# A change to a kernel

A Trainium2 kernel in raw Bass. Each change is traced through the code before it is run; then its result is given, and at the end why.

## The kernel

This version passes the check below. Parts that the changes do not touch are left out, as marked.

~~~python
from contextlib import ExitStack
import concourse.bass as bass
from concourse import mybir
F32, I32, U32, BF16 = mybir.dt.float32, mybir.dt.int32, mybir.dt.uint32, mybir.dt.bfloat16
ALU, ACT, AX = mybir.AluOpType, mybir.ActivationFunctionType, mybir.AxisListType
P = 128
EPS = 1e-5
WIN = 128
GT = 4
GE = GT * P
EA_GROUPS = 4
EA_SLOTS = 2
M_SLOTS = 7
M2_SLOTS = 4
HALF = GE // 2
NODE_SLOTS = 3
ROW_SLOTS = 4
SMALLEST = 1e-20
ZERO_COLS = 1024
def ceil_div(a, b):
    return -(-a // b)
def build(nc, x, src_main, src_tail, dst_main, dst_tail, dst, ea_main, ea_tail, W1, b1, g1, be1, W2, b2, g2, be2, W3, b3, out):
    N, NF = x.shape
    EF, E = ea_tail.shape[0], dst.shape[0]
    L = W1.shape[1]
    D2 = W2.shape[0]
    assert NF == P and L == 2 * P and D2 == NF + L + 1
    KC = D2 // P
    GF = E // GE
    TAIL = E - GF * GE
    assert 0 < TAIL <= P and src_main.shape[1] == GF * GT and 2 * EF == P
    NG = GF + 1
    TCOLS = GF * GT + 1
    BN_ = 4 * P
    EW = max(TCOLS, 3 * BN_)
    NH = ceil_div(N, P)
    NPAD = max(N + WIN, NH * P, 9600)
    NB = ceil_div(N, BN_)
    XC = 5
    XL = 2
    NXL = ceil_div(NB, XL)
    NXC = ceil_div(NB, XC)
    GC = ceil_div(NG, P)
    EAU = ceil_div(GF, EA_GROUPS)
    ODD_BANK = 4 * (NB % 2)
    assert NH <= P and KC == 3 and NB >= 2
    JOBS = [(b, c) for b in range(NB) for c in range(KC + 1)]
    RANGE, TURN, SEND, BACK = 1, 3, 5, 9
# ... lines 49 to 51 left out
    def block_nodes(b):
        return min(BN_, N - b * BN_)
    def tiles_of(b):
        return [(t, b * BN_ + t * P, min(P, N - b * BN_ - t * P)) for t in range(ceil_div(block_nodes(b), P))]
    def tiles(g):
        return GT if g < GF else 1
    def rows(g):
        return P if g < GF else TAIL
    P1_d = nc.dram_tensor("P1_d", (N, L), F32, kind="Internal").ap()
    m_d = nc.dram_tensor("m_d", (NG, P, GT * L), F32, kind="Internal").ap()
    range_d = nc.dram_tensor("range_d", (2 * GC, P), F32, kind="Internal").ap()
    cnt_d = nc.dram_tensor("cnt_d", (2, NH, P), F32, kind="Internal").ap()
    early_d = nc.dram_tensor("early_d", (KC, P, N), F32, kind="Internal").ap()
    with ExitStack() as ctx:
        def sb(name, shape, dt=F32):
            return ctx.enter_context(nc.sbuf_tensor(name, shape, dt))
        def sem(name):
            return ctx.enter_context(nc.semaphore(name))
        sums = sb("sums", [P, 2, NPAD])
        area = sb("area", [P, max(N, 12288)])
# ... lines 72 to 74 left out
        def early(cols, parts=P):
            a = taken[0]
            taken[0] += cols
            assert taken[0] <= 2 * NPAD
            return flat[0:parts, a:a + cols]
        grp = early(GC * GE)
        grp_f = grp[:, 0:GC * GE].rearrange("p (c e) -> p c e", c=GC)
        grp_i = grp[:, 0:GC * GE].bitcast(I32).rearrange("p (c e) -> p c e", c=GC)
        hT = [flat[:, BN_ * b:BN_ * b + BN_] for b in range(NB)]
        h_row = [early(BN_).rearrange("p (t f) -> p t f", t=4) for i in range(ROW_SLOTS)]
        p1_s = [area[:, 1024 * i:1024 * i + 1024].rearrange("p (t f) -> p t f", t=4) for i in range(ROW_SLOTS)]
        m_s = [area[:, 1024 * i:1024 * i + 1024] for i in range(M_SLOTS)]
# ... lines 87 to 90 left out
        edges = sb("edges", [P, 4 * EW])
        idx = edges[:, 0:TCOLS].bitcast(I32)
        dst_f = edges[:, EW:EW + TCOLS]
# ... lines 94 to 99 left out
        part = [slots[:, 4 + 2 * i:6 + 2 * i, :] for i in range(2)]
        x_n = [slots[:, i, :].rearrange("p (t f) -> p t f", t=4) for i in range(NODE_SLOTS)]
        o_n = [slots[:, 3 + i, :].rearrange("p (t f) -> p t f", t=4) for i in range(NODE_SLOTS)]
        at = 6144
        MEAN, EX2, VAR, SD, RS, A, C, INV, NEGT = range(9)
        bn_row = area[:, at:at + 9 * L].rearrange("p (s f) -> p s f", f=L)
        at += 9 * L
        sel = area[:, at:at + 4 * GT * WIN].rearrange("p (s k w) -> p s k w", s=4, k=GT)
        at += 4 * GT * WIN
        dist = area[:, at:at + 2 * GT * WIN].rearrange("p (s k w) -> p s k w", s=2, k=GT)
        assert at + 2 * GT * WIN <= 12288
        ident = sb("ident", [P, P])
        iota = sb("iota", [P, P])
        iota_b = sb("iota_b", [P, P], BF16)
        ones = sb("ones", [P, P])
# ... lines 115 to 134 left out
        rng = sb("rng", [P, 2 * GC])
        rngT = sb("rngT", [2 * GC, P])
        base_bc = early(GC * P)
        rng_row = early(2 * GC * P, 1)
        base_i = sb("base_i", [1, GC * P], I32)
        wide = sb("wide", [1, 1])
        wide_i = sb("wide_i", [1, 1], I32)
        hot_hi = sb("hot_hi", [P, 2, GT, P], BF16)
# ... lines 143 to 147 left out
        T = sb("T", [P, L])
# ... lines 149 to 155 left out
        psum = ctx.enter_context(nc.psum_tensor("psum", [P, 8, 512], F32))
        ps_m = [psum[:, 2 * i:2 * i + 2, :].rearrange("p a b -> p (a b)") for i in range(2)]
        ps_tot, ps_cnt, ps_col = psum[:, 4, :], psum[:, 5, :], psum[:, 7, :]
        ps_sum, ps_sq = psum[:, 0, :], psum[:, 2, :]
        ps_seg = [psum[:, i, 0:2 * WIN] for i in range(3)]
        ps_job = psum[:, 7, :]
        s_const = sem("s_const")
        s_w1 = sem("s_w1")
# ... lines 164 to 167 left out
        s_grp = sem("s_grp")
# ... lines 169 to 179 left out
        s_p1w = [sem(f"s_p1w{i}") for i in range(ROW_SLOTS)]
        s_rng, s_rngT, s_rngs, s_rngw, s_rngl = (sem(n) for n in ("s_rng", "s_rngT", "s_rngs", "s_rngw", "s_rngl"))
        s_flag = sem("s_flag")
        s_gat = [[sem(f"s_gat{i}_{k}") for k in range(GT)] for i in range(M_SLOTS)]
        s_ea = [sem(f"s_ea{i}") for i in range(EA_SLOTS)]
        s_eam = sem("s_eam")
        s_m = sem("s_m")
# ... lines 187 to 190 left out
        s_pick, s_tot, s_fin = sem("s_pick"), sem("s_tot"), sem("s_fin")
# ... lines 192 to 201 left out
        s_cntw = sem("s_cntw")
        s_ml = [sem(f"s_ml{i}") for i in range(M2_SLOTS)]
        s_r = sem("s_r")
        s_sel = sem("s_sel")
        s_dist = sem("s_dist")
        s_seg = sem("s_seg")
        s_add = sem("s_add")
        s_B = sem("s_B")
        fb_free, fb_ld, fb_m, fb_e, fb_s, fb_pe, fb_add, fb_wc = (
# ... lines 211 to 231 left out
        def row_tiles_dma(eng, dram, sbuf, b, to_sbuf, done):
            n = block_nodes(b)
            full = n // P
            parts = []
            if full:
                parts.append((dram[b * BN_:b * BN_ + full * P, :].rearrange("(t p) f -> p t f", p=P), sbuf[:, 0:full, :]))
            if n % P:
                parts.append((dram[b * BN_ + full * P:b * BN_ + n, :], sbuf[0:n % P, full, :]))
            for d, s in parts:
                eng.dma_start(s if to_sbuf else d, d if to_sbuf else s).then_inc(done, 16)
            return len(parts)
        def row_parts(b):
            n = block_nodes(b)
            return (1 if n // P else 0) + (1 if n % P else 0)
        def space_of_windows_free(eng):
            eng.wait_ge(s_job, len(JOBS))
            for q in (KC * NB - 2, KC * NB - 1):
                eng.wait_ge(s_jobw[q % 2], 16 * (q // 2 + 1))
        def full_and_rest(b):
            tl = tiles_of(b)
            full = sum(1 for q in tl if q[2] == P)
            return ([(0, full, P)] if full else []) + [(q[0], 1, q[2]) for q in tl if q[2] < P]
        def slot_count(b, per, slots=2):
            return 16 * sum(per(i) for i in range(b % slots, b + 1, slots))
        def table_written(eng):
            for b in range(max(0, NB - ROW_SLOTS), NB):
                eng.wait_ge(s_p1w[b % ROW_SLOTS], slot_count(b, row_parts, ROW_SLOTS))
# ... lines 259 to 261 left out
        def _(sp):
# ... lines 263 to 276 left out
            def load_indices():
                sp.wait_ge(s_ei0, 3)
                sp.dma_start(idx[:, 0:TCOLS - 1], src_main).then_inc(s_ei, 16)
                sp.dma_start(idx[0:TAIL, TCOLS - 1:], src_tail).then_inc(s_ei, 16)
                sp.dma_start(dst_hi_i[:, 0:TCOLS - 1], dst_main).then_inc(s_ei, 16)
                sp.dma_start(dst_hi_i[0:TAIL, TCOLS - 1:], dst_tail).then_inc(s_ei, 16)
                for c in range(GC):
                    n = min(P, GF - c * P)
                    sp.dma_start(grp_i[0:n, c, :], dst[c * GE * P:(c * P + n) * GE].rearrange("(g e) -> g e", e=GE)).then_inc(s_grp, 16)
                sp.dma_start(grp_i[GF % P:GF % P + 1, GF // P, :], dst[E - GE:E].rearrange("(g e) -> g e", g=1)).then_inc(s_grp, 16)
            def load_ea(u):
                if u >= EA_SLOTS:
                    sp.wait_ge(s_eam, EA_GROUPS * (u - EA_SLOTS + 1))
                a = u * EA_GROUPS * HALF
                n = min(EA_GROUPS * HALF, GF * HALF - a)
                sp.dma_start(ea_s[u % EA_SLOTS][:, 0:n], ea_main[:, a:a + n]).then_inc(s_ea[u % EA_SLOTS], 16)
# ... lines 293 to 301 left out
            def store_part(j):
                b, c = JOBS[j]
                if c == KC:
                    return
                n, q = block_nodes(b), KC * b + c
                sp.wait_ge(s_jobs, j + 1)
                sp.dma_start(early_d[c, :, b * BN_:b * BN_ + n], part_s[q % 2][:, 0:n]).then_inc(s_jobw[q % 2], 16)
# ... lines 309 to 331 left out
            with sp.If_eq(flag, 0):
                for g in range(NG):
                    if g >= M2_SLOTS:
                        sp.wait_ge(s_seg, g - M2_SLOTS + 1)
                    r, w = rows(g), tiles(g) * L
                    sp.dma_start(m_s[g % M2_SLOTS][0:r, 0:w], m_d[g, 0:r, 0:w]).then_inc(s_ml[g % M2_SLOTS], 16)
            with sp.Else():
                with sp.Fori(0, GF) as g:
                    sp.wait_ge(fb_free, g + 1)
                    sp.dma_start(m_s[0], m_d[bass.ds(g, 1), :, :].rearrange("g p w -> p (g w)")).then_inc(fb_ld, 16)
                sp.wait_ge(fb_free, GF + 1)
                sp.dma_start(m_s[0][0:TAIL, 0:L], m_d[GF, 0:TAIL, 0:L]).then_inc(fb_ld, 16)
            sp.wait_ge(s_cntw, 16)
            flat_cnt = cnt_d.rearrange("a h p -> a (h p)")
            def load_counts(b):
                n, c0 = block_nodes(b), b * BN_
                for a, d in ((0, cnt_bc), (1, inv_bc)):
                    sp.dma_start(d[b % 2][:, 0:n], flat_cnt[a, c0:c0 + n].partition_broadcast(P)).then_inc(s_cl[b % 2], 16)
            def load_third_plane(b):
                c0, z = b * BN_, min(N, (b + XC) * BN_)
                sp.dma_start(area[:, c0:z], early_d[2, :, c0:z]).then_inc(s_third[b // XC], 16)
# ... lines 353 to 376 left out
        def _(pool):
# ... lines 378 to 391 left out
            with nc.allow_non_contiguous_dma(reason="a few hundred parameters, once"):
                for v, c in ((g2, g2c), (be2, be2c), (b2, b2c), (W2[NF, :], W2bc)):
                    pool.dma_start(c[:, 0:KC], v[0:KC * P].rearrange("(c p) -> p c", p=P)).then_inc(s_wp, 16)
                    pool.dma_start(c[:, KC:], v[KC * P:].partition_broadcast(P)).then_inc(s_wp, 16)
            pool.memset(pick[:, :, :], 0.0).then_inc(s_pick, 1)
            pool.wait_ge(s_pick, 1)
            for i in range(4):
                pool.memset(pick[32 * i:32 * i + 1, i // 2, :], 1.0).then_inc(s_pick, 1)
            pool.wait_ge(s_ei, 64)
            table_written(pool)
            for g in range(NG):
# ... lines 403 to 406 left out
                for k in range(tiles(g)):
                    pool.indirect_dma_start(
                        out=m_s[s][0:r, k * L:(k + 1) * L], out_offset=None, in_=P1_d,
                        in_offset=bass.IndirectOffsetOnAxis(ap=idx[0:r, GT * g + k:GT * g + k + 1].bitcast(U32), axis=0),
                    ).then_inc(s_gat[s][k], 16)
            pool.wait_ge(s_cnts, 1)
            pool.dma_start(cnt_d.rearrange("a h p -> h a p"), cnt_s[:, :, :]).then_inc(s_cntw, 16)
            for b in range(NB):
                n, c0 = block_nodes(b), b * BN_
                pool.wait_ge(s_n00, b + 1)
                v = sums[:, :, c0:c0 + n]
                pool.tensor_tensor(v, v, inv_bc[b % 2][:, 0:n].unsqueeze(1).to_broadcast([P, 2, n]), ALU.mult).then_inc(s_n0, 1)
            for b in range(NB):
                pool.wait_ge(s_o, b + 1)
# ... lines 421 to 424 left out
        def _(act):
            act.wait_ge(s_const, 7)
            def chunk_tiles(c):
                return 4 * XL * c, min(4 * NB, 4 * XL * (c + 1))
            def ln_sqrt(c):
                a, z = chunk_tiles(c)
                act.wait_ge(s_lnmv, c + 1)
                act.activation(ln_r[:, a:z], ln_mv[:, a:z, 1], ACT.Sqrt, bias=eps[:, 0:1]).then_inc(s_lnsd, 1)
            def h_rows(b):
                if b >= ROW_SLOTS:
                    act.wait_ge(s_hT, b - ROW_SLOTS + 1)
                for t, a, r in tiles_of(b):
                    i = 4 * b + t
                    ins = act.activation(h_row[b % ROW_SLOTS][0:r, t, :], x_all[0:r, i, :], ACT.Relu,
                                         bias=ln_b[0:r, i:i + 1], scale=ln_r[0:r, i:i + 1])
                ins.then_inc(s_h, 1)
            def hT_copy(b):
                n = block_nodes(b)
                act.wait_ge(s_hT, b + 1)
                act.activation(hT[b][:, 0:n], psum[:, 6 + b % 2, 0:n], ACT.Copy).then_inc(s_hTs, 1)
# ... lines 445 to 477 left out
            act.wait_ge(s_var, 1)
            act.activation(bn_row[:, SD, :], bn_row[:, VAR, :], ACT.Sqrt, bias=eps[:, 0:1]).then_inc(s_sd, 1)
            space_of_windows_free(act)
            flag = act.alloc_register("wide_act")
            act.wait_ge(s_flag, 1)
            act.load(flag, wide_i[0:1, 0:1])
            with act.If_eq(flag, 0):
                for g in range(NG):
                    r, nt = rows(g), tiles(g)
                    if g >= 2:
                        act.wait_ge(s_sel, g - 1)
                    for k in range(max(1, nt - 1)):
                        ins = act.activation(dist[0:r, g % 2, k, :], iota[0:r, 0:WIN], ACT.Abs,
                                             bias=dst_f[0:r, GT * g + k:GT * g + k + 1])
                    ins.then_inc(s_dist, 1)
                    act.wait_ge(s_dist, g + 1)
                    if g >= 4:
                        act.wait_ge(s_seg, g - 3)
                    na = max(1, nt - 1)
                    act.activation(sel[0:r, g % 4, 0:na, :], dist[0:r, g % 2, 0:na, :], ACT.Relu,
                                   bias=ones[0:r, 0:1], scale=-1.0).then_inc(s_sel, 1)
            with act.Else():
                pass
            act.wait_ge(s_v2, 1)
            act.activation(bn2[:, 0, :], bn2_mv[:, :, 1], ACT.Sqrt, bias=eps[:, 0:1]).then_inc(s_sd2, 1)
            act.wait_ge(s_c2, 1)
            for b in range(NB):
# ... lines 505 to 513 left out
        def _(dve):
            steps = [0]
            def step(ins):
                steps[0] += 1
                ins.then_inc(s_v, 1)
                dve.wait_ge(s_v, steps[0])
            dve.wait_ge(s_const, 7)
            def ln_stats(c):
                lo, hi = c * XL, min(NB, c * XL + XL)
                dve.wait_ge(s_x[c], 16 * x_parts[c])
                tl = [(4 * b + t, r) for b in range(lo, hi) for t, _, r in tiles_of(b)]
                for i, r in tl:
                    ins = dve.bn_stats(ln_st[0:r, i, :], x_all[0:r, i, :])
                step(ins)
                for i, r in tl:
                    ins = dve.bn_aggr(ln_mv[0:r, i, :], ln_st[0:r, i, :])
                ins.then_inc(s_lnmv, 1)
            def ln_scale(c):
                a, z = 4 * XL * c, min(4 * NB, 4 * XL * (c + 1))
                dve.wait_ge(s_lnsd, c + 1)
                step(dve.reciprocal(ln_r[:, a:z], ln_r[:, a:z]))
                dve.scalar_tensor_tensor(ln_b[:, a:z], ln_mv[:, a:z, 0], -1.0, ln_r[:, a:z],
                                         ALU.mult, ALU.mult).then_inc(s_lnr, 1)
# ... lines 537 to 564 left out
            def split_destinations():
                dve.wait_ge(s_ei, 64)
                dve.tensor_copy(dst_f[:, :], dst_hi_i[:, :])
                step(dve.tensor_scalar(dst_lo_i[:, :], dst_hi_i[:, :], P - 1, None, ALU.bitwise_and))
                step(dve.tensor_scalar(dst_hi_i[:, :], dst_hi_i[:, :], P.bit_length() - 1, None,
                                       ALU.logical_shift_right))
                dve.tensor_copy(dst_hi, dst_hi_i[:, :])
                step(dve.tensor_copy(dst_lo, dst_lo_i[:, :]))
            def group_destinations():
                dve.wait_ge(s_grp, 16 * (GC + 1))
                step(dve.tensor_copy(grp_f, grp_i))
            def group_range():
                step(dve.tensor_reduce(rng[:, 0:GC], grp_f, AX.X, ALU.min))
                step(dve.tensor_reduce(rng[:, GC:], grp_f, AX.X, ALU.max))
                dve.tensor_tensor(rng[:, GC:], rng[:, GC:], rng[:, 0:GC], ALU.subtract).then_inc(s_rng, 1)
            def node_bias():
                dve.wait_ge(s_w, 16 * W_LOADS)
                dve.wait_ge(s_wp, 16 * COLUMN_LOADS)
                dve.scalar_tensor_tensor(b2c[:, :], W2bc[:, :], bcol[:, 0:1], b2c[:, :], ALU.mult, ALU.add).then_inc(s_sgn, 1)
# ... lines 584 to 601 left out
            def turned_ranges():
                dve.wait_ge(s_rngT, 1)
                dve.tensor_copy(rngT[:, :], psum[0:2 * GC, 7, 0:P]).then_inc(s_rngs, 1)
            def windows_of_groups():
                dve.wait_ge(s_rngl, 32)
                dve.tensor_copy(base_i[:, :], rng_row[:, 0:GC * P])
                step(dve.tensor_reduce(wide[:, :], rng_row[:, GC * P:], AX.X, ALU.max))
                step(dve.tensor_scalar(wide[:, :], wide[:, :], float(WIN), None, ALU.is_ge))
                dve.tensor_copy(wide_i[:, :], wide[:, :])
                dve.tensor_tensor(dst_f[:, TCOLS - 1:], base_bc[:, GF:GF + 1], dst_f[:, TCOLS - 1:], ALU.subtract)
                main = dst_f[:, 0:GF * GT].rearrange("p (g k) -> p g k", k=GT)
                dve.tensor_tensor(main, base_bc[:, 0:GF].unsqueeze(2).to_broadcast([P, GF, GT]), main,
                                  ALU.subtract).then_inc(s_flag, 1)
            ranges = {RANGE: group_destinations, RANGE + 1: group_range, TURN + 1: turned_ranges,
                      BACK: windows_of_groups}
            def one_hot(g):
                if g >= 2:
                    dve.wait_ge(s_cnt, g - 1)
                r = rows(g)
                for k in range(tiles(g)):
                    j = GT * g + k
                    dve.tensor_scalar(hot_hi[0:r, g % 2, k, 0:NH], iota_b[0:r, 0:NH], dst_hi[0:r, j:j + 1], None, ALU.is_equal)
                    ins = dve.tensor_scalar(hot_lo[0:r, g % 2, k, :], iota_b[0:r, :], dst_lo[0:r, j:j + 1], None, ALU.is_equal)
                ins.then_inc(s_hot, 1)
# ... lines 626 to 628 left out
            for g in range(NG):
# ... lines 630 to 635 left out
                    b = zero_block[g]
                    dve.wait_ge(s_job, (KC + 1) * (b + 1))
                    dve.memset(hT[b], 0.0)
                for k in range(tiles(g)):
                    dve.wait_ge(s_gat[s][k], 16 * (g // M_SLOTS + 1))
                dve.wait_ge(s_eam, g + 1)
                dve.tensor_tensor(m_s[s][0:r, 0:w], ps_m[g % 2][0:r, 0:w], m_s[s][0:r, 0:w], ALU.add).then_inc(s_m, 1)
                if g + 1 < NG:
                    one_hot(g + 1)
# ... lines 645 to 677 left out
            space_of_windows_free(dve)
            flag = dve.alloc_register("wide_dve")
            dve.load(flag, wide_i[0:1, 0:1])
            def clip(r, nt, slot):
                v = m_s[slot][0:r, 0:nt * L].rearrange("p (k f) -> p k f", f=L)
                return dve.tensor_tensor(v, v, T[0:r, :].unsqueeze(1).to_broadcast([r, nt, L]), ALU.max)
            with dve.If_eq(flag, 0):
                def add_window(g):
                    at = dve.value_load(base_i[0:1, g:g + 1], min_val=0, max_val=N - 1)
                    dve.wait_ge(s_seg, g + 1)
                    if g:
                        dve.wait_ge(s_add, g)
                    win = sums[:, :, bass.ds(at, WIN)]
                    dve.tensor_tensor(win, win, ps_seg[g % 3].rearrange("p (h w) -> p h w", h=2),
                                      ALU.add).then_inc(s_add, 1)
                for g in range(NG):
                    s = g % M2_SLOTS
                    if g < GF:
                        if g >= 4:
                            dve.wait_ge(s_seg, g - 3)
                        dve.tensor_scalar(sel[:, g % 4, GT - 1, :], iota[:, :], dst_f[:, GT * g + GT - 1:GT * g + GT],
                                          0.0, ALU.add, ALU.is_equal)
                    dve.wait_ge(s_ml[s], 16 * (g // M2_SLOTS + 1))
                    clip(rows(g), tiles(g), s).then_inc(s_r, 1)
                    if g >= 2:
                        add_window(g - 2)
                add_window(NG - 2)
                add_window(NG - 1)
                dve.wait_ge(s_add, NG)
                dve.memset(fb_t[:, :], 0.0).then_inc(s_B, 1)
            with dve.Else():
                def group(g, r, nt, first):
                    dve.wait_ge(fb_ld, (g + 1) * 16)
                    clip(r, nt, 0).then_inc(fb_m, 1)
                    if first is None:
                        dve.tensor_copy(fb_hi[0:r, 0:nt], dst_hi[0:r, TCOLS - 1:]).then_inc(fb_m, 1)
                        dve.tensor_copy(fb_lo[0:r, 0:nt], dst_lo[0:r, TCOLS - 1:]).then_inc(fb_m, 1)
                    else:
                        dve.tensor_copy(fb_hi[:, :], dst_hi[:, bass.ds(g * GT, GT)]).then_inc(fb_m, 1)
                        dve.tensor_copy(fb_lo[:, :], dst_lo[:, bass.ds(g * GT, GT)]).then_inc(fb_m, 1)
                    dve.memset(fb_w[:, :], 0.0).then_inc(fb_m, 1)
                    dve.wait_ge(fb_m, (g + 1) * 4)
                    dve.tensor_copy(fb_t[:, :], fb_w[:, :])
                    with dve.Fori(0, NH) as w:
                        i = g * NH + w
                        dve.tensor_scalar(fb_eq[0:r, 0:nt], fb_hi[0:r, 0:nt], fb_w[0:r, 0:1], None,
                                          ALU.is_equal).then_inc(fb_e, 1)
                        dve.wait_ge(fb_e, i + 1)
                        for k in range(nt):
                            ins = dve.tensor_scalar(fb_sel[0:r, k, :], iota[0:r, :], fb_lo[0:r, k:k + 1],
                                                    fb_eq[0:r, k:k + 1], ALU.is_equal, ALU.mult)
                        ins.then_inc(fb_s, 1)
                        dve.tensor_scalar(fb_w[:, :], fb_w[:, :], 1.0, None, ALU.add).then_inc(fb_wc, 1)
                        dve.wait_ge(fb_wc, i + 1)
                        dve.wait_ge(fb_pe, i + 1)
                        win = sums[:, :, bass.ds(w * P, P)]
                        dve.tensor_tensor(win, win, psum[:, 0, 0:2 * P].rearrange("p (h w) -> p h w", h=2),
                                          ALU.add).then_inc(fb_add, 1)
                        dve.wait_ge(fb_add, i + 1)
                    dve.memset(fb_t[:, :], 0.0).then_inc(fb_free, 1)
# ... lines 738 to 749 left out
            def centre(b):
                n, c0 = block_nodes(b), b * BN_
                dve.wait_ge(s_cl[b % 2], 32 * (b // 2 + 1))
                for h in range(2):
                    v = sums[:, h, c0:c0 + n]
                    ins = dve.scalar_tensor_tensor(v, cnt_bc[b % 2][:, 0:n], negt_col[:, h:h + 1], v, ALU.mult, ALU.add)
                ins.then_inc(s_n00, 1)
            def pre(b):
                n, c0, bank = block_nodes(b), b * BN_, 4 * (b % 2)
                dve.wait_ge(s_n1, b + 1)
                dve.wait_ge(s_third[b // XC], 16)
                dve.wait_ge(s_pl[b % 2], 16 * (b // 2 + 1))
                for t0, m, r in full_and_rest(b):
                    v = odd[0:r, 4 * b + t0:4 * b + t0 + m]
                    dve.tensor_tensor(v, v, psum[0:r, bank + KC, t0:t0 + m], ALU.add).then_inc(s_oadd, 1)
                for c, early in enumerate((part[b % 2][:, 0, 0:n], part[b % 2][:, 1, 0:n], area[:, c0:c0 + n])):
                    ins = dve.tensor_tensor(plane[c][:, c0:c0 + n], psum[:, bank + c, 0:n], early, ALU.add)
                ins.then_inc(s_n1s, 1)
            def statistics(b):
                n, c0 = block_nodes(b), b * BN_
                dve.wait_ge(s_n1s, b + 1)
                for c in range(KC):
                    ins = dve.bn_stats(bn2_st[:, c, b, :], plane[c][:, c0:c0 + n])
                ins.then_inc(s_bst, 1)
            def odd_sums():
                dve.wait_ge(s_oadd, sum(len(full_and_rest(b)) for b in range(NB)))
                step(dve.tensor_tensor(odd_sq[:, :], odd[:, :], odd[:, :], ALU.mult))
                dve.tensor_reduce(odd_sum[:, 0:1], odd[:, :], AX.X, ALU.add)
                dve.tensor_reduce(odd_sum[:, 1:2], odd_sq[:, :], AX.X, ALU.add).then_inc(s_odd, 1)
# ... lines 779 to 824 left out
        def _(pe):
            pe.wait_ge(s_const, 7)
            pe.wait_ge(s_sgn, 1)
            def turn(b):
                pe.wait_ge(s_h, b + 1)
                if b >= 2:
                    pe.wait_ge(s_hTs, b - 1)
                for t, _, r in tiles_of(b):
                    ins = pe.transpose(psum[:, 6 + b % 2, t * P:t * P + r], h_row[b % ROW_SLOTS][0:r, t, :], ident[0:r, 0:r])
                ins.then_inc(s_hT, 1)
            def table(b):
                pe.wait_ge(s_hTs, b + 1)
                if b >= 2:
                    pe.wait_ge(s_p1, b - 1)
                for t, _, r in tiles_of(b):
                    ins = pe.matmul(ps_m[b % 2][0:r, t * L:(t + 1) * L], hT[b][:, t * P:t * P + r], W1a[:, :],
                                    start=True, stop=True)
                ins.then_inc(s_p1m, 1)
# ... lines 843 to 861 left out
            def early_part(j):
                b, c = JOBS[j]
                pe.wait_ge(s_jobs, j)
                pe.wait_ge(s_rngs, 1)
                if c < KC:
                    n = block_nodes(b)
                    ins = pe.matmul(ps_job[:, 0:n], W2s[:, 0, c * P:(c + 1) * P], hT[b][:, 0:n], start=True, stop=True)
                else:
                    for t, _, r in tiles_of(b):
                        ins = pe.matmul(ps_job[0:r, t:t + 1], hT[b][:, t * P:t * P + r], W2s[:, 0, KC * P:],
                                        start=True, stop=True)
                ins.then_inc(s_job, 1)
# ... lines 874 to 914 left out
            def window(nt, r, slot, sel_k, width, bank_ap, done):
                for k in range(nt):
                    for h in range(2):
                        ins = pe.matmul(bank_ap[:, h * width:(h + 1) * width],
                                        m_s[slot][0:r, k * L + h * P:k * L + (h + 1) * P], sel_k(k)[0:r, :],
                                        start=(k == 0 and h == 0), stop=(k == nt - 1), skip_group_check=True)
                ins.then_inc(done, 1)
            flag = pe.alloc_register("wide_pe")
            pe.wait_ge(s_flag, 1)
            pe.load(flag, wide_i[0:1, 0:1])
            with pe.If_eq(flag, 0):
                for g in range(NG):
                    pe.wait_ge(s_r, g + 1)
                    pe.wait_ge(s_sel, g + 1)
                    if g >= 3:
                        pe.wait_ge(s_add, g - 2)
                    window(tiles(g), rows(g), g % M2_SLOTS, lambda k, g=g: sel[:, g % 4, k, :], WIN, ps_seg[g % 3], s_seg)
            with pe.Else():
                with pe.Fori(0, GF) as g:
                    with pe.Fori(0, NH) as w:
# ... lines 935 to 966 left out
def kernel(x, src, dst, edge_attr_64, L0_gnn_u, L0_gnn_W1, L0_gnn_b1, L0_gnn_g1, L0_gnn_be1, L0_gnn_W2,
# ... lines 968 to 970 left out
    from concourse.bass_utils import run_bass_kernel_spmd
    src, dst = np.asarray(src), np.asarray(dst)
    full = src.shape[0] // GE * GE
    def columns(v):
        return np.ascontiguousarray(v[:full].reshape(-1, P).T), np.ascontiguousarray(v[full:].reshape(-1, 1))
    src_main, src_tail = columns(src)
    dst_main, dst_tail = columns(dst)
    ea = np.asarray(edge_attr_64)
    f = ea.shape[1]
    ea_main = ea[:full].reshape(full // GE, 2, HALF, f).transpose(1, 3, 0, 2).reshape(2 * f, full // 2)
    ea_tail = ea[full:].T
    arrays = {
        "x": x, "src_main": src_main, "src_tail": src_tail, "dst_main": dst_main, "dst_tail": dst_tail, "dst": dst,
# ... lines 984 to 989 left out
    aps = {k: nc.dram_tensor(f"in_{k}", v.shape, mybir.dt.from_np(v.dtype), kind="ExternalInput").ap()
           for k, v in arrays.items()}
    o = nc.dram_tensor("out", arrays["x"].shape, F32, kind="ExternalOutput").ap()
# ... lines 993 to 996 left out
~~~

## The check

Each version is built for the chip and then run in the instruction-level simulator with its race detector on. The run must end, and the outputs must be finite and agree with the reference within bounds. A version can fail by a data race, a semaphore race, a deadlock, NaN or inf, wrong values, a read of memory that it has not written, or a refusal by the build. The simulator fills memory that was never written with NaN and refuses most reads of bytes that still belong to an earlier tile.

## Change 1, to the kernel above

~~~diff
--- before.py
+++ after.py
@@ -11,7 +11,10 @@
 EA_GROUPS = 4
 EA_SLOTS = 2
 M_SLOTS = 7
-M2_SLOTS = 4
+M2_SLOTS = 9
+SG = 3
+SPAN = 32
+EB = SG * P
 HALF = GE // 2
 NODE_SLOTS = 3
 ROW_SLOTS = 4
@@ -40,7 +43,10 @@
     XL = 2
     NXL = ceil_div(NB, XL)
     NXC = ceil_div(NB, XC)
-    GC = ceil_div(NG, P)
+    FULL_S = GF // SG
+    NS = FULL_S + 1
+    assert GF == SG * FULL_S + 1 and GT * SPAN == P
+    GC = ceil_div(GT * NS, P)
     EAU = ceil_div(GF, EA_GROUPS)
     ODD_BANK = 4 * (NB % 2)
     assert NH <= P and KC == 3 and NB >= 2
@@ -53,6 +59,8 @@
         return min(BN_, N - b * BN_)
     def tiles_of(b):
         return [(t, b * BN_ + t * P, min(P, N - b * BN_ - t * P)) for t in range(ceil_div(block_nodes(b), P))]
+    def groups_of(s):
+        return range(s * SG, min(NG, (s + 1) * SG))
     def tiles(g):
         return GT if g < GF else 1
     def rows(g):
@@ -77,9 +85,9 @@
             taken[0] += cols
             assert taken[0] <= 2 * NPAD
             return flat[0:parts, a:a + cols]
-        grp = early(GC * GE)
-        grp_f = grp[:, 0:GC * GE].rearrange("p (c e) -> p c e", c=GC)
-        grp_i = grp[:, 0:GC * GE].bitcast(I32).rearrange("p (c e) -> p c e", c=GC)
+        grp = early(GC * EB)
+        grp_f = grp[:, 0:GC * EB].rearrange("p (c e) -> p c e", c=GC)
+        grp_i = grp[:, 0:GC * EB].bitcast(I32).rearrange("p (c e) -> p c e", c=GC)
         hT = [flat[:, BN_ * b:BN_ * b + BN_] for b in range(NB)]
         h_row = [early(BN_).rearrange("p (t f) -> p t f", t=4) for i in range(ROW_SLOTS)]
         p1_s = [area[:, 1024 * i:1024 * i + 1024].rearrange("p (t f) -> p t f", t=4) for i in range(ROW_SLOTS)]
@@ -100,14 +108,20 @@
         part = [slots[:, 4 + 2 * i:6 + 2 * i, :] for i in range(2)]
         x_n = [slots[:, i, :].rearrange("p (t f) -> p t f", t=4) for i in range(NODE_SLOTS)]
         o_n = [slots[:, 3 + i, :].rearrange("p (t f) -> p t f", t=4) for i in range(NODE_SLOTS)]
-        at = 6144
-        MEAN, EX2, VAR, SD, RS, A, C, INV, NEGT = range(9)
-        bn_row = area[:, at:at + 9 * L].rearrange("p (s f) -> p s f", f=L)
-        at += 9 * L
-        sel = area[:, at:at + 4 * GT * WIN].rearrange("p (s k w) -> p s k w", s=4, k=GT)
-        at += 4 * GT * WIN
-        dist = area[:, at:at + 2 * GT * WIN].rearrange("p (s k w) -> p s k w", s=2, k=GT)
-        assert at + 2 * GT * WIN <= 12288
+        MEAN, EX2, VAR, SD, RS, A = range(6)
+        C, INV, NEGT = EX2, VAR, SD
+        assert 6 * L <= EW
+        bn_row = edges[:, 0:6 * L].rearrange("p (s f) -> p s f", f=L)
+        m2_s = [area[:, 1024 * i:1024 * i + 1024] for i in range(M2_SLOTS)]
+        at = 1024 * M2_SLOTS
+        sel = area[:, at:at + 3 * SG * P].rearrange("p (s t w) -> p s t w", s=3, w=SPAN)
+        at += 3 * SG * P
+        place = area[:, at:at + 3 * WIN].rearrange("p (s w) -> p s w", s=3)
+        at += 3 * WIN
+        dist = area[:, at:at + 2 * WIN].rearrange("p (s w) -> p s w", s=2)
+        at += 2 * WIN
+        slot_s = area[:, at:at + 3 * L].rearrange("p (s f) -> p s f", s=3)
+        assert at + 3 * L <= 12288
         ident = sb("ident", [P, P])
         iota = sb("iota", [P, P])
         iota_b = sb("iota_b", [P, P], BF16)
@@ -135,8 +149,12 @@
         rng = sb("rng", [P, 2 * GC])
         rngT = sb("rngT", [2 * GC, P])
         base_bc = early(GC * P)
+        win_bc = early(NS)
         rng_row = early(2 * GC * P, 1)
-        base_i = sb("base_i", [1, GC * P], I32)
+        win_row = early(3 * NS + 4, 1)
+        slot_no = sb("slot_no", [P, 1])
+        off_n = sb("off_n", [P, NS])
+        base_i = sb("base_i", [1, NS], I32)
         wide = sb("wide", [1, 1])
         wide_i = sb("wide_i", [1, 1], I32)
         hot_hi = sb("hot_hi", [P, 2, GT, P], BF16)
@@ -157,7 +175,8 @@
         ps_m = [psum[:, 2 * i:2 * i + 2, :].rearrange("p a b -> p (a b)") for i in range(2)]
         ps_tot, ps_cnt, ps_col = psum[:, 4, :], psum[:, 5, :], psum[:, 7, :]
         ps_sum, ps_sq = psum[:, 0, :], psum[:, 2, :]
-        ps_seg = [psum[:, i, 0:2 * WIN] for i in range(3)]
+        ps_slot = [psum[:, i, 0:L] for i in range(3)]
+        ps_seg = [psum[:, 3 + i, 0:2 * WIN] for i in range(3)]
         ps_job = psum[:, 7, :]
         s_const = sem("s_const")
         s_w1 = sem("s_w1")
@@ -202,8 +221,12 @@
         s_cntw = sem("s_cntw")
         s_ml = [sem(f"s_ml{i}") for i in range(M2_SLOTS)]
         s_r = sem("s_r")
+        s_slotno = sem("s_slotno")
         s_sel = sem("s_sel")
         s_dist = sem("s_dist")
+        s_place = sem("s_place")
+        s_l1 = sem("s_l1")
+        s_slot = sem("s_slot")
         s_seg = sem("s_seg")
         s_add = sem("s_add")
         s_B = sem("s_B")
@@ -281,9 +304,14 @@
                 sp.dma_start(dst_hi_i[:, 0:TCOLS - 1], dst_main).then_inc(s_ei, 16)
                 sp.dma_start(dst_hi_i[0:TAIL, TCOLS - 1:], dst_tail).then_inc(s_ei, 16)
                 for c in range(GC):
-                    n = min(P, GF - c * P)
-                    sp.dma_start(grp_i[0:n, c, :], dst[c * GE * P:(c * P + n) * GE].rearrange("(g e) -> g e", e=GE)).then_inc(s_grp, 16)
-                sp.dma_start(grp_i[GF % P:GF % P + 1, GF // P, :], dst[E - GE:E].rearrange("(g e) -> g e", g=1)).then_inc(s_grp, 16)
+                    n = min(P, GT * FULL_S - c * P)
+                    if n > 0:
+                        sp.dma_start(grp_i[0:n, c, :], dst[c * EB * P:(c * P + n) * EB].rearrange("(g e) -> g e", e=EB)).then_inc(s_grp, 16)
+                for k in range(GT):
+                    row = GT * FULL_S + k
+                    end = E if k == GT - 1 else FULL_S * SG * GE + (k + 1) * P
+                    sp.dma_start(grp_i[row % P:row % P + 1, row // P, :],
+                                 dst[end - EB:end].rearrange("(g e) -> g e", g=1)).then_inc(s_grp, 16)
             def load_ea(u):
                 if u >= EA_SLOTS:
                     sp.wait_ge(s_eam, EA_GROUPS * (u - EA_SLOTS + 1))
@@ -332,9 +360,9 @@
             with sp.If_eq(flag, 0):
                 for g in range(NG):
                     if g >= M2_SLOTS:
-                        sp.wait_ge(s_seg, g - M2_SLOTS + 1)
+                        sp.wait_ge(s_l1, g - M2_SLOTS + 1)
                     r, w = rows(g), tiles(g) * L
-                    sp.dma_start(m_s[g % M2_SLOTS][0:r, 0:w], m_d[g, 0:r, 0:w]).then_inc(s_ml[g % M2_SLOTS], 16)
+                    sp.dma_start(m2_s[g % M2_SLOTS][0:r, 0:w], m_d[g, 0:r, 0:w]).then_inc(s_ml[g % M2_SLOTS], 16)
             with sp.Else():
                 with sp.Fori(0, GF) as g:
                     sp.wait_ge(fb_free, g + 1)
@@ -393,6 +421,9 @@
                 for v, c in ((g2, g2c), (be2, be2c), (b2, b2c), (W2[NF, :], W2bc)):
                     pool.dma_start(c[:, 0:KC], v[0:KC * P].rearrange("(c p) -> p c", p=P)).then_inc(s_wp, 16)
                     pool.dma_start(c[:, KC:], v[KC * P:].partition_broadcast(P)).then_inc(s_wp, 16)
+            for k in range(GT):
+                pool.iota(slot_no[k * SPAN:(k + 1) * SPAN, :], pattern=[[1, 1]], base=0, channel_multiplier=1,
+                          allow_small_or_imprecise_dtypes=True).then_inc(s_slotno, 1)
             pool.memset(pick[:, :, :], 0.0).then_inc(s_pick, 1)
             pool.wait_ge(s_pick, 1)
             for i in range(4):
@@ -411,6 +442,21 @@
                     ).then_inc(s_gat[s][k], 16)
             pool.wait_ge(s_cnts, 1)
             pool.dma_start(cnt_d.rearrange("a h p -> h a p"), cnt_s[:, :, :]).then_inc(s_cntw, 16)
+            space_of_windows_free(pool)
+            pool.wait_ge(s_eam, NG)
+            pool.wait_ge(s_flag, 1)
+            flag = pool.alloc_register("wide_pool")
+            pool.load(flag, wide_i[0:1, 0:1])
+            with pool.If_eq(flag, 0):
+                for s in range(NS):
+                    n = groups_of(s)[-1] * GT + tiles(groups_of(s)[-1]) - s * SG * GT
+                    if s >= 3:
+                        pool.wait_ge(s_l1, (s - 2) * SG)
+                    pool.tensor_tensor(sel[:, s % 3, 0:n, :],
+                                       dst_f[:, s * SG * GT:s * SG * GT + n].unsqueeze(2).to_broadcast([P, n, SPAN]),
+                                       iota[:, 0:SPAN].unsqueeze(1).to_broadcast([P, n, SPAN]), ALU.is_equal).then_inc(s_sel, 1)
+            with pool.Else():
+                pass
             for b in range(NB):
                 n, c0 = block_nodes(b), b * BN_
                 pool.wait_ge(s_n00, b + 1)
@@ -478,24 +524,28 @@
             act.wait_ge(s_var, 1)
             act.activation(bn_row[:, SD, :], bn_row[:, VAR, :], ACT.Sqrt, bias=eps[:, 0:1]).then_inc(s_sd, 1)
             space_of_windows_free(act)
+            act.wait_ge(s_eam, NG)
             flag = act.alloc_register("wide_act")
             act.wait_ge(s_flag, 1)
             act.load(flag, wide_i[0:1, 0:1])
             with act.If_eq(flag, 0):
-                for g in range(NG):
-                    r, nt = rows(g), tiles(g)
-                    if g >= 2:
-                        act.wait_ge(s_sel, g - 1)
-                    for k in range(max(1, nt - 1)):
-                        ins = act.activation(dist[0:r, g % 2, k, :], iota[0:r, 0:WIN], ACT.Abs,
-                                             bias=dst_f[0:r, GT * g + k:GT * g + k + 1])
-                    ins.then_inc(s_dist, 1)
-                    act.wait_ge(s_dist, g + 1)
-                    if g >= 4:
-                        act.wait_ge(s_seg, g - 3)
-                    na = max(1, nt - 1)
-                    act.activation(sel[0:r, g % 4, 0:na, :], dist[0:r, g % 2, 0:na, :], ACT.Relu,
-                                   bias=ones[0:r, 0:1], scale=-1.0).then_inc(s_sel, 1)
+                def place_slots(s):
+                    if s >= 2:
+                        act.wait_ge(s_place, s - 1)
+                    act.activation(dist[:, s % 2, :], iota[:, 0:WIN], ACT.Abs, bias=off_n[:, s:s + 1]).then_inc(s_dist, 1)
+                    act.wait_ge(s_dist, s + 1)
+                    if s >= 3:
+                        act.wait_ge(s_seg, s - 2)
+                    act.activation(place[:, s % 3, :], dist[:, s % 2, :], ACT.Relu,
+                                   bias=ones[:, 0:1], scale=-1.0).then_inc(s_place, 1)
+                place_slots(0)
+                for s in range(NS):
+                    if s + 1 < NS:
+                        place_slots(s + 1)
+                    act.wait_ge(s_l1, groups_of(s)[-1] + 1)
+                    if s >= 3:
+                        act.wait_ge(s_seg, s - 2)
+                    act.activation(slot_s[:, s % 3, :], ps_slot[s % 3], ACT.Copy).then_inc(s_slot, 1)
             with act.Else():
                 pass
             act.wait_ge(s_v2, 1)
@@ -571,12 +621,11 @@
                 dve.tensor_copy(dst_hi, dst_hi_i[:, :])
                 step(dve.tensor_copy(dst_lo, dst_lo_i[:, :]))
             def group_destinations():
-                dve.wait_ge(s_grp, 16 * (GC + 1))
+                dve.wait_ge(s_grp, 16 * (ceil_div(GT * FULL_S, P) + GT))
                 step(dve.tensor_copy(grp_f, grp_i))
             def group_range():
                 step(dve.tensor_reduce(rng[:, 0:GC], grp_f, AX.X, ALU.min))
-                step(dve.tensor_reduce(rng[:, GC:], grp_f, AX.X, ALU.max))
-                dve.tensor_tensor(rng[:, GC:], rng[:, GC:], rng[:, 0:GC], ALU.subtract).then_inc(s_rng, 1)
+                dve.tensor_reduce(rng[:, GC:], grp_f, AX.X, ALU.max).then_inc(s_rng, 1)
             def node_bias():
                 dve.wait_ge(s_w, 16 * W_LOADS)
                 dve.wait_ge(s_wp, 16 * COLUMN_LOADS)
@@ -604,14 +653,32 @@
                 dve.tensor_copy(rngT[:, :], psum[0:2 * GC, 7, 0:P]).then_inc(s_rngs, 1)
             def windows_of_groups():
                 dve.wait_ge(s_rngl, 32)
-                dve.tensor_copy(base_i[:, :], rng_row[:, 0:GC * P])
-                step(dve.tensor_reduce(wide[:, :], rng_row[:, GC * P:], AX.X, ALU.max))
-                step(dve.tensor_scalar(wide[:, :], wide[:, :], float(WIN), None, ALU.is_ge))
+                dve.wait_ge(s_slotno, GT)
+                low, high = rng_row[:, 0:GT * NS], rng_row[:, GC * P:GC * P + GT * NS]
+                win_low, win_high, most = win_row[:, 0:NS], win_row[:, NS:2 * NS], win_row[:, 3 * NS:3 * NS + 2]
+                step(dve.tensor_reduce(win_low, low.rearrange("p (s k) -> p s k", k=GT), AX.X, ALU.min))
+                dve.tensor_copy(base_i[:, :], win_low)
+                step(dve.tensor_reduce(win_high, high.rearrange("p (s k) -> p s k", k=GT), AX.X, ALU.max))
+                step(dve.tensor_tensor(high, high, low, ALU.subtract))
+                step(dve.tensor_tensor(win_high, win_high, win_low, ALU.subtract))
+                step(dve.tensor_reduce(most[:, 0:1], high, AX.X, ALU.max))
+                step(dve.tensor_reduce(most[:, 1:2], win_high, AX.X, ALU.max))
+                step(dve.tensor_scalar(most[:, 0:1], most[:, 0:1], float(SPAN), None, ALU.is_ge))
+                step(dve.tensor_scalar(most[:, 1:2], most[:, 1:2], float(WIN), None, ALU.is_ge))
+                step(dve.tensor_tensor(wide[:, :], most[:, 0:1], most[:, 1:2], ALU.max))
                 dve.tensor_copy(wide_i[:, :], wide[:, :])
-                dve.tensor_tensor(dst_f[:, TCOLS - 1:], base_bc[:, GF:GF + 1], dst_f[:, TCOLS - 1:], ALU.subtract)
-                main = dst_f[:, 0:GF * GT].rearrange("p (g k) -> p g k", k=GT)
-                dve.tensor_tensor(main, base_bc[:, 0:GF].unsqueeze(2).to_broadcast([P, GF, GT]), main,
-                                  ALU.subtract).then_inc(s_flag, 1)
+                step(dve.tensor_reduce(win_bc, base_bc[:, 0:GT * NS].rearrange("p (s k) -> p s k", k=GT), AX.X, ALU.min))
+                base4 = base_bc[:, 0:GT * NS].rearrange("p (s k) -> p s k", k=GT)
+                for k in range(GT):
+                    part_k = slice(k * SPAN, (k + 1) * SPAN)
+                    dve.scalar_tensor_tensor(off_n[part_k, :], win_bc[part_k, :], slot_no[part_k, 0:1], base4[part_k, :, k],
+                                             ALU.subtract, ALU.subtract)
+                main = dst_f[:, 0:FULL_S * SG * GT].rearrange("p (s i k) -> p s i k", i=SG, k=GT)
+                for i in range(SG):
+                    dve.tensor_tensor(main[:, :, i, :], main[:, :, i, :], base4[:, 0:FULL_S, :], ALU.subtract)
+                at = FULL_S * SG * GT
+                dve.tensor_tensor(dst_f[:, at:at + GT], dst_f[:, at:at + GT], base4[:, FULL_S, :], ALU.subtract)
+                dve.tensor_tensor(dst_f[:, at + GT:], dst_f[:, at + GT:], base4[:, FULL_S, GT - 1:], ALU.subtract).then_inc(s_flag, 1)
             ranges = {RANGE: group_destinations, RANGE + 1: group_range, TURN + 1: turned_ranges,
                       BACK: windows_of_groups}
             def one_hot(g):
@@ -678,37 +745,32 @@
             space_of_windows_free(dve)
             flag = dve.alloc_register("wide_dve")
             dve.load(flag, wide_i[0:1, 0:1])
-            def clip(r, nt, slot):
-                v = m_s[slot][0:r, 0:nt * L].rearrange("p (k f) -> p k f", f=L)
+            def clip(slot, r, nt):
+                v = slot[0:r, 0:nt * L].rearrange("p (k f) -> p k f", f=L)
                 return dve.tensor_tensor(v, v, T[0:r, :].unsqueeze(1).to_broadcast([r, nt, L]), ALU.max)
             with dve.If_eq(flag, 0):
-                def add_window(g):
-                    at = dve.value_load(base_i[0:1, g:g + 1], min_val=0, max_val=N - 1)
-                    dve.wait_ge(s_seg, g + 1)
-                    if g:
-                        dve.wait_ge(s_add, g)
+                def add_window(s):
+                    at = dve.value_load(base_i[0:1, s:s + 1], min_val=0, max_val=N - 1)
+                    dve.wait_ge(s_seg, s + 1)
+                    if s:
+                        dve.wait_ge(s_add, s)
                     win = sums[:, :, bass.ds(at, WIN)]
-                    dve.tensor_tensor(win, win, ps_seg[g % 3].rearrange("p (h w) -> p h w", h=2),
+                    dve.tensor_tensor(win, win, ps_seg[s % 3].rearrange("p (h w) -> p h w", h=2),
                                       ALU.add).then_inc(s_add, 1)
                 for g in range(NG):
                     s = g % M2_SLOTS
-                    if g < GF:
-                        if g >= 4:
-                            dve.wait_ge(s_seg, g - 3)
-                        dve.tensor_scalar(sel[:, g % 4, GT - 1, :], iota[:, :], dst_f[:, GT * g + GT - 1:GT * g + GT],
-                                          0.0, ALU.add, ALU.is_equal)
                     dve.wait_ge(s_ml[s], 16 * (g // M2_SLOTS + 1))
-                    clip(rows(g), tiles(g), s).then_inc(s_r, 1)
-                    if g >= 2:
-                        add_window(g - 2)
-                add_window(NG - 2)
-                add_window(NG - 1)
-                dve.wait_ge(s_add, NG)
+                    clip(m2_s[s], rows(g), tiles(g)).then_inc(s_r, 1)
+                    if g >= SG and g % SG == 1:
+                        add_window(g // SG - 1)
+                for s in range((NG - 2) // SG, NS):
+                    add_window(s)
+                dve.wait_ge(s_add, NS)
                 dve.memset(fb_t[:, :], 0.0).then_inc(s_B, 1)
             with dve.Else():
                 def group(g, r, nt, first):
                     dve.wait_ge(fb_ld, (g + 1) * 16)
-                    clip(r, nt, 0).then_inc(fb_m, 1)
+                    clip(m_s[0], r, nt).then_inc(fb_m, 1)
                     if first is None:
                         dve.tensor_copy(fb_hi[0:r, 0:nt], dst_hi[0:r, TCOLS - 1:]).then_inc(fb_m, 1)
                         dve.tensor_copy(fb_lo[0:r, 0:nt], dst_lo[0:r, TCOLS - 1:]).then_inc(fb_m, 1)
@@ -923,12 +985,35 @@
             pe.wait_ge(s_flag, 1)
             pe.load(flag, wide_i[0:1, 0:1])
             with pe.If_eq(flag, 0):
+                def slot_sums(g):
+                    s, i = g // SG, g % SG
+                    pe.wait_ge(s_r, g + 1)
+                    if i == 0:
+                        pe.wait_ge(s_sel, s + 1)
+                        if s >= 3:
+                            pe.wait_ge(s_slot, s - 2)
+                    r = rows(g)
+                    for k in range(tiles(g)):
+                        j = k if g < GF else GT - 1
+                        last = g == groups_of(s)[-1] or (g == GF - 1 and k < GT - 1)
+                        ins = pe.matmul(ps_slot[s % 3][j * SPAN:(j + 1) * SPAN, :], sel[0:r, s % 3, i * GT + k, :],
+                                        m2_s[g % M2_SLOTS][0:r, k * L:(k + 1) * L], start=(i == 0), stop=last,
+                                        skip_group_check=True)
+                    ins.then_inc(s_l1, 1)
+                def node_sums(s):
+                    pe.wait_ge(s_slot, s + 1)
+                    pe.wait_ge(s_place, s + 1)
+                    if s >= 3:
+                        pe.wait_ge(s_add, s - 2)
+                    for h in range(2):
+                        ins = pe.matmul(ps_seg[s % 3][:, h * WIN:(h + 1) * WIN], slot_s[:, s % 3, h * P:(h + 1) * P],
+                                        place[:, s % 3, :], start=True, stop=True)
+                    ins.then_inc(s_seg, 1)
                 for g in range(NG):
-                    pe.wait_ge(s_r, g + 1)
-                    pe.wait_ge(s_sel, g + 1)
-                    if g >= 3:
-                        pe.wait_ge(s_add, g - 2)
-                    window(tiles(g), rows(g), g % M2_SLOTS, lambda k, g=g: sel[:, g % 4, k, :], WIN, ps_seg[g % 3], s_seg)
+                    slot_sums(g)
+                    if g >= SG and g % SG == 0:
+                        node_sums(g // SG - 1)
+                node_sums(NS - 1)
             with pe.Else():
                 with pe.Fori(0, GF) as g:
                     with pe.Fori(0, NH) as w:
@@ -971,13 +1056,17 @@
     from concourse.bass_utils import run_bass_kernel_spmd
     src, dst = np.asarray(src), np.asarray(dst)
     full = src.shape[0] // GE * GE
+    def spread(v):
+        whole = full // (SG * GE) * (SG * GE)
+        w = v[:whole].reshape((-1, GT, SG, P) + v.shape[1:]).swapaxes(1, 2).reshape((whole,) + v.shape[1:])
+        return np.concatenate([w, v[whole:full]])
     def columns(v):
-        return np.ascontiguousarray(v[:full].reshape(-1, P).T), np.ascontiguousarray(v[full:].reshape(-1, 1))
+        return np.ascontiguousarray(spread(v).reshape(-1, P).T), np.ascontiguousarray(v[full:].reshape(-1, 1))
     src_main, src_tail = columns(src)
     dst_main, dst_tail = columns(dst)
     ea = np.asarray(edge_attr_64)
     f = ea.shape[1]
-    ea_main = ea[:full].reshape(full // GE, 2, HALF, f).transpose(1, 3, 0, 2).reshape(2 * f, full // 2)
+    ea_main = spread(ea).reshape(full // GE, 2, HALF, f).transpose(1, 3, 0, 2).reshape(2 * f, full // 2)
     ea_tail = ea[full:].T
     arrays = {
         "x": x, "src_main": src_main, "src_tail": src_tail, "dst_main": dst_main, "dst_tail": dst_tail, "dst": dst,
~~~

### Trace

1. Hunks in order.
- Constants: `M2_SLOTS` 4→9; `SG=3`, `SPAN=32`, `EB=384`.
- Counts: `FULL_S`, `NS`, `GC` from `GT * NS`, and an assert on `GF`.
- `grp` is resized to `GC * EB`.
- `bn_row` moves to `edges[:, 0:1536]` with `C, INV, NEGT = EX2, VAR, SD`. `m2_s`, `sel`, `place`, `dist` and `slot_s` are laid in `area`.
- New buffers: `win_bc`, `win_row`, `slot_no`, `off_n`; `base_i` shrinks.
- PSUM: `ps_slot` takes banks 0-2, `ps_seg` banks 3-5.
- Semaphores: `s_slotno`, `s_place`, `s_l1`, `s_slot`.
- SP: range loads per slot, and m2 loads gated by `s_l1`.
- Pool: iota, then `sel` for all supergroups. ACT: `place_slots` and a copy of `ps_slot`.
- DVE: ranges, offsets, `add_window` per supergroup. PE: `slot_sums`, `node_sums`.
- Host: `spread`.

2. Area layout. `m2_s` covers 0..9215. `sel` is 3·384 = 1152 columns, 9216..10367, viewed as 3×12×32. `place` runs to 10751, `dist` to 11007, `slot_s` (768) to 11775. The assert against 12288 holds.

3. Edge order. `spread` turns (GT, SG, P) into (SG, GT, P), so tile (i,k) of a supergroup holds original chunk 3k+i. Slot k therefore owns 384 consecutive edges, and row 4s+k of `grp` loads `dst[(4s+k)*384 : +384]`. These agree. `columns` uses `spread` for src and dst, and `ea_main` uses it too. The odd group `whole:full` stays in natural order.

4. Last supergroup. With GF=3F+1, its groups are 3F and 3F+1. Rows 4F+k load `dst[end-384:end]`, with `end` = F·1536+(k+1)·128 for k<3 and E for k=3. Since TAIL≤128, k=3 covers chunk 3 and the tail. Extra earlier edges only lower the base or widen the range, and the flag accounts for that. Rows come in fours and 128 is a multiple of four, so no quartet straddles a chunk. There are `ceil(4F/128)+4` DMAs, equal to the DVE wait. When 4F=128m, `n > 0` skips an empty load, so the count still holds.

5. Does uninitialised `grp` reach the result? Rows past 4·NS may enter the reductions, but `low`, `high` and `base4` are cut to `GT * NS`. Whether the rest is cleared is in left-out lines; `tensor_copy(grp_f, grp_i)` covered all rows before as well. The used rows are all loaded.

6. Offsets. `off_n = win - j - base`, so |w+off| is zero at w = base-win+j, the right column. `slot_no` is four iotas of 32 partitions each; `dve.wait_ge(s_slotno, GT)` precedes the read. This reads as 0..31 per quarter if channel numbering starts at the operand, which the Trainium skill does not say. All inputs of the `scalar_tensor_tensor` start on the same quadrant. `win_bc`, `win_low` and `most` are written through `step`, which waits. `most` occupies columns 3NS and 3NS+1 of a 3NS+4 row.

7. `dst_f`. `main` is [P,F,3,4] minus `base4[:, 0:F, :]`, over columns 0..12F-1. Four more columns use supergroup F, and TCOLS = 12F+5 leaves one tail column using k=3. The sign is dst-base, as `is_equal` against iota 0..31 needs. `s_flag` sits on the last write, and the Vector queue is strict FIFO. ACT and Pool both wait for it before reading `off_n` or `dst_f`.

8. Pool operands. `sel` at s has n=12; the last has n = (GF·4+1)-12F = 5. Inputs and output are all SBUF, so the PSUM ban is not touched. For s=3 the wait is `s_l1 >= 3`: groups 0..2 have finished reading slot 0. Rows beyond TAIL in the tail column are computed, but PE reads `sel[0:r, ...]`.

9. PE slot sums. Output is `ps_slot[s%3][32j:32j+32, :]`, 256 fp32 columns, within a bank. Could the four starts in one bank destroy each other? The Trainium skill, under "PSUM — Partial Sum Buffer", makes the cleared region the bank times the quadrants written, so each start at i=0 clears only its own quadrant. Column tile starts 0, 32, 64 and 96 are legal. The tail has i=(3F+1)%3=1, j=3, start False, and accumulates on k=3 of group 3F. All 128 partitions are written in every supergroup, so ACT reads no stale row.

10. Node sums. The two halves of `ps_seg` both use start=True. The second clears bits, not data, and nothing accumulates afterwards, so the first half survives.

11. First trips. SP loads groups 0..8 without a wait; g=9 needs `s_l1>=1`. DVE clips 0..3, then clips 4 before `add_window(0)`, which needs `s_seg>=1`. PE does slot_sums 0..3, needing `s_r>=4` and `s_sel>=2`, then `node_sums(0)`, needing `s_slot>=1`, `s_place>=1`. ACT runs place(0), place(1), then waits `s_l1>=3` and copies. No cycle.

12. Middle trip. ACT at s=3 calls place(4), waiting `s_seg>=2`. `node_sums(1)` follows slot_sums(6), which needs `s_r>=7`, and itself needs slot copy 1. DVE clips group 6 after add_window(0) and only blocks at g=7, after its own clip. Pool's sel(3) needs `s_l1>=3`. PE at s=3 waits `s_slot>=1` before reusing bank 0. The chain advances.

13. Last trip. DVE at g=3F+1 clips, then adds window F-1; PE issued `node_sums(F-1)` after slot_sums(3F). The tail loop is `range(3F//3, F+1)`, giving only F. PE ends with `node_sums(F)`. There are NS increments of `s_add`, and `wait_ge(s_add, NS)` closes.

14. Ring reuse. `dist` (2) waits `s_place>=s-1`; `place` and `slot_s` (3) wait `s_seg>=s-2`; `ps_seg` waits `s_add>=s-2`; m2 slot g%9 waits `s_l1>=g-8`. ACT reads bank s%3 while PE writes another slot bank and banks 3-5, so the bank rule holds.

15. Moved `ps_seg` against banks 3-5. Those hold `ps_m[1]`, `ps_tot` and `ps_cnt`. The first node sum follows `s_slot` from ACT and `s_r` from DVE, both after their statistics work in queue order. The later phase waits behind `s_B`.

16. `bn_row` over `idx`. DVE waits every `s_gat[s][k]` before forming `m_s`, so gathers have consumed `idx` before the later statistics. Aliases C, INV and NEGT replace EX2, VAR and SD; the print shows SD computed from VAR, but the order of the rest is left out.

17. m2 slots 4..8 over old data. SP's waits between its stores and the If are left out too. ACT and Pool received `s_eam`, and Pool `space_of_windows_free`. No printed line shows SP without an equivalent, and it must already wait for the m_d stores, which follow `s_m` and so `s_eam`. Reads by the earlier owners' users remain the open point.

18. Pool writes `sel` without waiting for the statistics. After the gathers and before the first `sel` write its waits are `s_cnts`, `s_job`, `s_jobw`, `s_eam` and `s_flag`. A scratch buffer of squares at 9216.. would be the risk; the layout is left out.

19. Weighing: arithmetic, start flags, ring waits and trip counts all close. The riskiest access is SP loading `m2_s[7]` and `m2_s[8]`, closed only partly by the s_m/`s_eam` chain. Second is Pool's early `sel`, closed by `pool.wait_ge(s_eam, NG)` and `space_of_windows_free(pool)`. The expectation is a pass, with a data race in the reused area as the main alternative.

Verdict before the run: it passes the check (chance of passing: 70 in 100).

### Result

The version was refused by the build.

~~~text
AssertionError: tensor_tensor on nc.gpsimd: is_equal with in0 dt.float32, in1 dt.float32 and out dt.float32 has no Pool-engine datapath: with a floating-point out the Pool engine runs only pow, or add, subtract and mult on floating-point inputs (neuron-cc: NCC_IBIR766 "the Pool engine only supports pow/add/subtract/mult for float TensorTensor", or NCC_IXCG966 / NCC_IXCG083 when in0 is a 32- or 64-bit integer); use nc.vector.tensor_tensor
  line 1082, in kernel: build(nc, **aps, out=o)
  line 404, in build: @block.gpsimd
  line 455, in _: pool.tensor_tensor(sel[:, s % 3, 0:n, :],
~~~

## Trying a fix

The message says that `tensor_tensor` on `nc.gpsimd` has no Pool datapath for `is_equal` when `in0`, `in1` and `out` are float32; with a floating-point output only pow, add, subtract and mult run. The call is `pool.tensor_tensor(sel[:, s % 3, 0:n, :], ...)`, line 455 of the message. `dst_f`, `iota` and `sel` are all float32, and its last argument `ALU.is_equal` set the refusal off. The only other printed Pool `tensor_tensor` uses `ALU.mult`, which is allowed. One repair is to build the same 0/1 selection on an engine with the comparison, keeping one `s_sel` increment per supergroup and the `s_l1` reuse wait. The Vector queue suits: it already compares these operands' kinds and runs the loop over groups. The emptied Pool branch goes.

~~~diff
--- before.py
+++ after.py
@@ -443,19 +443,4 @@
             pool.wait_ge(s_cnts, 1)
             pool.dma_start(cnt_d.rearrange("a h p -> h a p"), cnt_s[:, :, :]).then_inc(s_cntw, 16)
-            space_of_windows_free(pool)
-            pool.wait_ge(s_eam, NG)
-            pool.wait_ge(s_flag, 1)
-            flag = pool.alloc_register("wide_pool")
-            pool.load(flag, wide_i[0:1, 0:1])
-            with pool.If_eq(flag, 0):
-                for s in range(NS):
-                    n = groups_of(s)[-1] * GT + tiles(groups_of(s)[-1]) - s * SG * GT
-                    if s >= 3:
-                        pool.wait_ge(s_l1, (s - 2) * SG)
-                    pool.tensor_tensor(sel[:, s % 3, 0:n, :],
-                                       dst_f[:, s * SG * GT:s * SG * GT + n].unsqueeze(2).to_broadcast([P, n, SPAN]),
-                                       iota[:, 0:SPAN].unsqueeze(1).to_broadcast([P, n, SPAN]), ALU.is_equal).then_inc(s_sel, 1)
-            with pool.Else():
-                pass
             for b in range(NB):
                 n, c0 = block_nodes(b), b * BN_
@@ -744,4 +729,5 @@
             step(dve.tensor_scalar(T[:, :], bn_row[:, NEGT, :], -1.0, None, ALU.mult))
             space_of_windows_free(dve)
+            dve.wait_ge(s_flag, 1)
             flag = dve.alloc_register("wide_dve")
             dve.load(flag, wide_i[0:1, 0:1])
@@ -750,4 +736,11 @@
                 return dve.tensor_tensor(v, v, T[0:r, :].unsqueeze(1).to_broadcast([r, nt, L]), ALU.max)
             with dve.If_eq(flag, 0):
+                def select_slots(s):
+                    n = groups_of(s)[-1] * GT + tiles(groups_of(s)[-1]) - s * SG * GT
+                    if s >= 3:
+                        dve.wait_ge(s_l1, (s - 2) * SG)
+                    dve.tensor_tensor(sel[:, s % 3, 0:n, :],
+                                      dst_f[:, s * SG * GT:s * SG * GT + n].unsqueeze(2).to_broadcast([P, n, SPAN]),
+                                      iota[:, 0:SPAN].unsqueeze(1).to_broadcast([P, n, SPAN]), ALU.is_equal).then_inc(s_sel, 1)
                 def add_window(s):
                     at = dve.value_load(base_i[0:1, s:s + 1], min_val=0, max_val=N - 1)
@@ -760,4 +753,6 @@
                 for g in range(NG):
                     s = g % M2_SLOTS
+                    if g % SG == 0:
+                        select_slots(g // SG)
                     dve.wait_ge(s_ml[s], 16 * (g // M2_SLOTS + 1))
                     clip(m2_s[s], rows(g), tiles(g)).then_inc(s_r, 1)
~~~

The Vector engine has the comparison, so the refusal goes. At g = 3s the new wait asks for supergroup s-3 only, whose groups are all clipped and whose needed windows are added, so no cycle forms; `add_window(0)` at g = 4 follows `select_slots(1)` at g = 3. `s_sel` still reaches NS. The build stopped in the Pool block, so a fault in later blocks, or a race in the reused columns of `area`, may have been hidden. A pass remains more likely than not. Chance of passing: 72 in 100.

The patched version failed with a data race.

~~~text
RaceCondition: Serialization hazard (Pool instruction with Q7 core 2 writing SBUF partitions 32-47 then Pool instruction with Q7 core 0 writing SBUF partitions 32-47): the earlier instruction is Pool instruction #15 and engine Pool is only synchronized with Pool instructions through #14 when the current instruction issues; two Q7 cores both reading, or both writing, the same 16 SBUF partitions at the same time can corrupt data and hang the Pool engine (seen on trn2 hardware). Make the Pool engine wait for the earlier instruction's completion before it issues the current one.
Earlier instruction:
I-2397 :  PL TensorScalarAffineSelect out=[dt.float32@ident_set:[[128, 128], [1, 128]]] in=[R[Pool_val_1065353216_2398], dt.float32@ident_set:[[128, 128], [1, 128]]] base=0 pattern=[[-1, 128]] channel_multiplier=1 compare_op=AluOpType.not_equal fill_value=nan  update:S[s_const]++1
[cut]
~~~

### A second try, on top of the first

The first fault is gone: the build completed, and a hazard it hid now shows. Pool instruction #15, the `ident_set` select over 128 partitions, has Q7 core 2 writing partitions 32-47; a following Pool instruction has core 0 writing them, with waits reaching only #14. The message is cut before naming it. The new `pool.iota` loop likely does: cores count from the operand's start, so `k = 1` puts core 0 on partition 32. Leaving the loop, `pool.memset(pick[:, :, :], 0.0)` puts core 2 there again, unwaited. A repair must keep each core on its usual partitions. Waits would be needed on both sides; one full-height iota needs none. It gives p, so the Vector engine must subtract `k * SPAN` per quarter, and its `s_slotno` count becomes 1.

~~~diff
--- before.py
+++ after.py
@@ -422,7 +422,6 @@
                     pool.dma_start(c[:, 0:KC], v[0:KC * P].rearrange("(c p) -> p c", p=P)).then_inc(s_wp, 16)
                     pool.dma_start(c[:, KC:], v[KC * P:].partition_broadcast(P)).then_inc(s_wp, 16)
-            for k in range(GT):
-                pool.iota(slot_no[k * SPAN:(k + 1) * SPAN, :], pattern=[[1, 1]], base=0, channel_multiplier=1,
-                          allow_small_or_imprecise_dtypes=True).then_inc(s_slotno, 1)
+            pool.iota(slot_no[:, :], pattern=[[1, 1]], base=0, channel_multiplier=1,
+                      allow_small_or_imprecise_dtypes=True).then_inc(s_slotno, 1)
             pool.memset(pick[:, :, :], 0.0).then_inc(s_pick, 1)
             pool.wait_ge(s_pick, 1)
@@ -639,5 +638,5 @@
             def windows_of_groups():
                 dve.wait_ge(s_rngl, 32)
-                dve.wait_ge(s_slotno, GT)
+                dve.wait_ge(s_slotno, 1)
                 low, high = rng_row[:, 0:GT * NS], rng_row[:, GC * P:GC * P + GT * NS]
                 win_low, win_high, most = win_row[:, 0:NS], win_row[:, NS:2 * NS], win_row[:, 3 * NS:3 * NS + 2]
@@ -657,4 +656,5 @@
                 for k in range(GT):
                     part_k = slice(k * SPAN, (k + 1) * SPAN)
+                    step(dve.tensor_scalar(slot_no[part_k, 0:1], slot_no[part_k, 0:1], -float(k * SPAN), None, ALU.add))
                     dve.scalar_tensor_tensor(off_n[part_k, :], win_bc[part_k, :], slot_no[part_k, 0:1], base4[part_k, :, k],
                                              ALU.subtract, ALU.subtract)
~~~

A 128-partition iota gives every Q7 core its own sixteen partitions, as in the select before it and the `pick` memset after it, so that hazard closes on both sides. The Vector engine turns p into 0..31 exactly, and `step` orders each result before its use as a scalar. Its count `steps` grows by itself. Unseen faults remain possible in the reused `area` columns, in the aliased `bn_row` slots or in SP's early loads. Chance of passing: 72 in 100.

The patched version passed the check.

The run confirms that both patches together pass, and by that they cure both faults for the check; they were not run on a chip. The mask moves from Pool to the Vector queue, so the change's use of Pool for it, and its overlap with clipping, is given up. The added `dve.wait_ge(s_flag, 1)` was not tested alone and is not proven necessary. The second try named the iota by inference, because the message is cut before the later instruction. The second patch changes no other Pool instruction, and the hazard is gone with it. The message also names another repair, a wait for completion, so the try's sentence that a repair must keep each core on its usual partitions is too strong.

## Why change 1 failed

The deciding rule for the mask is the one in the build's message: which operators the Pool engine runs when the output is floating-point. Before the change `sel` held one-hot values over `WIN` columns, which came from the Vector engine's `tensor_scalar` and from Abs and Relu on ACT, so this mask needed no comparison on Pool.

The second fault has a rule of its own. In a Pool compute instruction the Q7 cores are counted from the operand's start partition. The Trainium skill, under "GPSIMD Engine Reference", adds that consecutive Pool instructions are not a barrier between the cores. An operand that starts at partition 32 therefore gives a different core partitions that an operand starting at 0 gives to core 2, and only a wait on completion or an explicit drain separates them. Before the change the four quarter-height iotas did not exist. That hazard is real on trn2.

On a chip. The build refuses this version, so no program exists and nothing reaches a chip.

The trace in hindsight. Step 8, "Pool operands", went wrong. It checked that both inputs and the output lie in SBUF and counted n = 12 and n = 5, but never asked whether the Pool engine has the operator for float32. The printed comparisons of this kind, as in `one_hot` and in the old `sel` fill, are all issued through `dve`, and the move to another engine was itself in the diff.

Step 6 missed the second fault. It asked which values the four iotas write, but not which Q7 cores write them, nor what orders them against the Pool instructions before them and the `pick` memset after them. The patched version uses one iota over all 128 partitions and subtracts `k * SPAN` on the Vector engine.

Step 7 let one increment, on the last `dst_f` write, stand for the Vector writes issued before it, as the passing kernel also does. Step 17 said that SP "must already wait", which no printed line shows. No run shows a failure at either place.

To carry over. When a change moves an elementwise operation to the Pool engine, check the operator together with its input and output dtypes against what that engine runs, in addition to checking that the operands are in SBUF. A float32 comparison in `tensor_tensor` is refused there. For every Pool compute instruction that starts at a partition other than 0, also work out which Q7 core gets which partitions, and look for a completion wait or an explicit drain between it and any earlier or later Pool instruction in which another core reads the partitions that this one reads, or writes those that it writes.
